# A change to a kernel

A Trainium2 kernel in Tile. Each change is traced through the code before it is run; then its result is given, and at the end why.

## The inputs

From the reference program:

~~~python
kernel_name = 'mk_xattn_seq_d1_seqx_r4_64a91f'
~~~

The reference program's inputs, by name, type and shape:

~~~text
x: float32 [16, 112, 320]
ctx_2048: float32 [16, 375, 512]
fside_S_0: float32 [112]
L0_xattn_W_q: float32 [320, 320]
L0_xattn_W_k: float32 [512, 320]
L0_xattn_W_v: float32 [512, 320]
L0_xattn_W_k_ip: float32 [512, 320]
L0_xattn_W_v_ip: float32 [512, 320]
L0_xattn_W_out: float32 [320, 320]
L0_xattn_b_out: float32 [320]
~~~

## The kernel

This version passes the check below.

~~~python
from contextlib import ExitStack
import concourse.bass as bass
import concourse.tile as tile
from concourse import mybir
from concourse.masks import make_identity
from concourse._compat import with_exitstack
F32 = mybir.dt.float32
F32R = mybir.dt.float32r
BF16 = mybir.dt.bfloat16
F16 = mybir.dt.float16
AF = mybir.ActivationFunctionType
ALU = mybir.AluOpType
AX = mybir.AxisListType
PSUM = bass.MemoryType.PSUM
S, C, E, H, DH = 112, 320, 512, 20, 16
TT, NI = 371, 4
TP = TT + 1
XW = NI + TP
EK = E // 128
HT = ((0, 0, 128, 0, 0, 8), (1, 0, 128, 64, 0, 8), (2, 0, 32, 0, 8, 2), (2, 32, 32, 64, 8, 2))
CK = ((0, 128), (1, 128), (2, 64))
T0 = (0, 116, 244)
TN = (116, 128, 127)
TE = (116, 244, 372)
US = 264
UO = DH + NI
UW = 2 * US + UO + TE[2]
MC = 4
LEAD = 10
STEP = 980.0
EPS = 1e-12
@with_exitstack
def xattn_kernel(ctx: ExitStack, tc: tile.TileContext, x, xT, cT, ipT, ipN, fs,
                 wq, wk, wv, wki, wvi, wo, bo, sel, msk, one, out):
    nc = tc.nc
    NB = x.shape[0]
    NH = NB * H
    NTOK = ipN.shape[0]
    pe, act, dve, pool, sp = nc.tensor, nc.scalar, nc.vector, nc.gpsimd, nc.sync
    cp = ctx.enter_context(tc.tile_pool(name="cp", bufs=1))
    p1 = ctx.enter_context(tc.tile_pool(name="p1", bufs=1))
    p2 = ctx.enter_context(tc.tile_pool(name="p2", bufs=2))
    p3 = ctx.enter_context(tc.tile_pool(name="p3", bufs=3))
    pn_pool = ctx.enter_context(tc.tile_pool(name="pn", bufs=LEAD + 2))
    psS = ctx.enter_context(tc.tile_pool(name="psS", bufs=2, space=PSUM))
    psT = ctx.enter_context(tc.tile_pool(name="psT", bufs=2, space=PSUM))
    psZ = ctx.enter_context(tc.tile_pool(name="psZ", bufs=2, space=PSUM))
    psM = psT
    psA = ctx.enter_context(tc.tile_pool(name="psA", bufs=2, space=PSUM))
    todo = {}
    now = [0]
    def at(delay, eng, fn):
        todo.setdefault((now[0] + delay, eng), []).append(fn)
    def run(eng):
        for fn in todo.pop((now[0], eng), []):
            fn()
    moves = []
    def restack(n=3):
        for _ in range(min(n, len(moves))):
            moves.pop(0)()
    def run_all():
        while todo:
            for eng in "avp":
                run(eng)
            restack(99)
            now[0] += 1
    class Chain:
        LAG = {"vv": 0, "va": 1, "vm": 2, "vp": 2, "av": 1, "am": 2, "aa": 0, "ma": 0, "mv": 0, "mm": 0,
               "pv": 2, "pp": 1, "pm": 1, "ap": 1, "mp": 1, "pa": 1}
        def __init__(self):
            self.ops, self.ready, self.last = [], 0, None
        def add(self, *ops):
            if not self.ops:
                self.last = None
            self.ops.extend(ops)
        def take(self, eng):
            if not self.ops or self.ops[0][0] != eng:
                return None
            if self.last and now[0] < self.last[1] + self.LAG[self.last[0] + eng]:
                return None
            op = self.ops.pop(0)
            op[1]()
            self.last = (eng, now[0])
            return op[2] if len(op) > 2 else 0
        def drain(self):
            while self.ops:
                self.ops.pop(0)[1]()
    mq, gq, dq = Chain(), Chain(), Chain()
    def trickle(n=1):
        for _ in range(n):
            for q in (mq, gq, dq):
                if q.take("v") is not None:
                    break
    def pA():
        return psA.tile([128, 512], F32, tag="A", name="pa")
    def pM():
        return psM.tile([128, 512], F32, tag="T", name="pm")
    def pcopy(dst, src):
        pool.tensor_scalar(dst, src, 1.0, 1.0, ALU.mult, ALU.mult)
    def slot(u):
        return u[:, 0:3 * US].rearrange("p (k w) -> p k w", w=US)[:, :, 0:DH]
    ident = cp.tile([128, 128], F32, name="ident")
    make_identity(nc, ident)
    identh = cp.tile([128, 128], F16, name="identh")
    dve.tensor_copy(identh, ident)
    half = cp.tile([128, H], F32, name="half")
    dve.memset(half, 0.5)
    KS = [cp.tile([128, H // 2, XW], F16, name=f"KS{i}") for i in range(2)]
    QS = [cp.tile([128, H // 2 * S + 16], F16, name=f"QS{i}") for i in range(2)]
    QV = [t[:, 0:H // 2 * S].rearrange("p (h s) -> p h s", s=S) for t in QS]
    PL = [cp.tile([128, 3, 128], BF16, name=f"PL{i}") for i in range(4)]
    U = [[cp.tile([128, 2, UW], F32R, name=f"U{i}{j}") for j in range(2)] for i in range(2)]
    Ub = [[cp.tile([128, UW], BF16, name=f"Ub{i}{j}") for j in range(2)] for i in range(2)]
    def ones(j):
        for p in (48, 112):
            sp.dma_start(KS[j][p:p + 3], one.rearrange("p (h t) -> p h t", t=XW))
    def fill_constants():
        for t in QS:
            dve.memset(t[:, H // 2 * S:], 0.0)
        for t in PL:
            dve.memset(t[:, :, S:128], 0.0)
        for i in range(2):
            dve.memset(U[i][0][:, :, UO + TE[0]:US].bitcast(F32), 0.0)
            dve.memset(Ub[i][0][:, UO + TE[0]:US], 0.0)
    def load(w, q=sp):
        rows, parts = w.shape[0], []
        for k in range(0, -(-rows // 128), 2):
            raw = p1.tile([128, 2, C], F32, tag="wraw", name="wraw", bufs=6)
            n = min(2, rows // 128 - k)
            if n > 0:
                q.dma_start(raw[:, 0:n], w[128 * k:128 * (k + n)].rearrange("(k p) c -> p k c", p=128))
                parts.append((raw[:, 0:n], k, k + n, 128))
            else:
                r = rows - 128 * k
                q.dma_start(raw[0:r, 0], w[128 * k:rows])
                parts.append((raw[0:r, 0:1], k, k + 1, r))
        return parts
    def parts_of(parts, nk, nm, engs):
        hi = cp.tile([128, nk, C], F32R, name=nm + "h")
        lo = cp.tile([128, nk, C], F32R, name=nm + "l")
        for j, (raw, k0, k1, p) in enumerate(parts):
            e = engs[j]
            act.copy(hi[0:p, k0:k1], raw)
            e.tensor_tensor(lo[0:p, k0:k1], raw, hi[0:p, k0:k1].bitcast(F32), ALU.subtract)
        return hi, lo
    fst = cp.tile([S, 1], F32, name="fst")
    bob = cp.tile([S, C], F32, name="bob")
    mskt = cp.tile([80, C], F32, name="mskt")
    iph = cp.tile([128, EK, NTOK], F32R, name="iph")
    ipl = cp.tile([128, EK, NTOK], F32R, name="ipl")
    kip = cp.tile([128, 3, 2, NTOK], F16, name="kip")
    vip = cp.tile([NTOK, C], F32, name="vip")
    def image_keys(ipTt, parts):
        for mt, m in CK:
            ps = pA()
            n = 0
            for raw, k0, k1, _ in parts:
                for k in range(k0, k1):
                    pe.matmul(ps[0:m, 0:NTOK], raw[:, k - k0, 128 * mt:128 * mt + m], ipTt[:, k], start=n == 0, stop=n == EK - 1)
                    n += 1
            act.copy(kip[0:m, mt, 0], ps[0:m, 0:NTOK])
            dve.tensor_tensor(kip[0:m, mt, 1], ps[0:m, 0:NTOK], kip[0:m, mt, 0], ALU.subtract)
    def image_norm(ipNt):
        ss = cp.tile([NTOK, 1], F32, name="ss")
        ipj = p2.tile([NTOK, E], F32, tag="V", name="ipj")
        dve.scalar_tensor_tensor(out=ipj, in0=ipNt, scalar=1.0, in1=ipNt, op0=ALU.mult, op1=ALU.mult, accum_out=ss)
        pool.tensor_tensor(ss, ss, half[0:NTOK, 0:1], ALU.pow)
        dve.tensor_scalar(ss, ss, EPS, None, ALU.max)
        dve.reciprocal(ss, ss)
        dve.tensor_scalar(ipj, ipNt, ss, None, ALU.mult)
        pt = pA()
        for k in range(EK):
            pe.transpose(pt[:, k * NTOK:(k + 1) * NTOK], ipj[:, k * 128:(k + 1) * 128], ident[0:NTOK, 0:NTOK])
        ptv = pt[:, 0:EK * NTOK].rearrange("p (k t) -> p k t", k=EK)
        act.copy(iph, ptv)
        dve.tensor_tensor(ipl, ptv, iph.bitcast(F32), ALU.subtract)
    def image_values(ipTt, parts):
        ps = pA()
        n = 0
        for raw, k0, k1, _ in parts:
            for k in range(k0, k1):
                pe.matmul(ps[0:NTOK, 0:C], ipTt[:, k], raw[:, k - k0], start=n == 0, stop=n == EK - 1)
                n += 1
        act.copy(vip, ps[0:NTOK, 0:C])
    V, QP, RAW, XR, XS = {}, {}, {}, {}, {}
    NM, LS, IPS, ZT, QQ, RL, N2 = {}, {}, {}, {}, {}, {}, {}
    PN, PF, PH, SP_, ZP, TPs = {}, {}, {}, {}, {}, {}
    ready = set()
    seen = {"T": -1, "Z": -1, "K": -1, "U": -1, "M": -1}
    def fetch_ctx(b):
        for k in range(EK):
            raw = p1.tile([128, TP], F32, tag="craw", name="craw", bufs=4)
            sp.dma_start(raw, cT[b, 128 * k:128 * k + 128])
            RAW[b, k] = raw
    def fetch_x(g):
        w = min(2, NB - 2 * g) * S
        raw = p1.tile([128, 3, 2 * S], F32, tag="xr", name="xr")
        sp.dma_start(raw[:, 0:2, 0:w], xT[0:256, 2 * g * S:2 * g * S + w].rearrange("(k p) t -> p k t", p=128))
        sp.dma_start(raw[0:64, 2, 0:w], xT[256:320, 2 * g * S:2 * g * S + w])
        XR[g] = raw
    def qsplit(g):
        w = min(2, NB - 2 * g) * S
        raw = XR.pop(g)
        xh = p1.tile([128, 3, 2 * S], F32R, tag="xh", name="xh")
        xl = p1.tile([128, 3, 2 * S], F32R, tag="xl", name="xl")
        XS[g] = xh, xl
        for k0, k1, p in ((0, 2, 128), (2, 3, 64)):
            at(0, "a", lambda k0=k0, k1=k1, p=p: act.copy(xh[0:p, k0:k1, 0:w], raw[0:p, k0:k1, 0:w]))
            at(0, "v", lambda k0=k0, k1=k1, p=p: dve.tensor_tensor(
                xl[0:p, k0:k1, 0:w], raw[0:p, k0:k1, 0:w], xh[0:p, k0:k1, 0:w].bitcast(F32), ALU.subtract))
        at(0, "p", lambda: ready.add(("x", g)))
    open_ = [0]
    def close():
        open_[0] -= 1
    def qproj(g):
        w = min(2, NB - 2 * g) * S
        while ("x", g) not in ready:
            yield -1
        xh, xl = XS.pop(g)
        QP[g] = qp = p1.tile([128, 3, 2, 2 * S], F16, tag="qp", name="qp")
        for mt, m in CK:
            while open_[0] > 1:
                yield -1
            open_[0] += 1
            ps = pA()
            n = 0
            for k, p in CK:
                for a, b in ((WQh, xh), (WQl, xh), (WQh, xl)):
                    pe.matmul(ps[0:m, 0:w], a[0:p, k, 128 * mt:128 * mt + m], b[0:p, k, 0:w], start=n == 0, stop=n == 8)
                    n += 1
                    yield 105
            def evac(mt=mt, m=m, ps=ps):
                q1, q2 = (qp[0:m, mt, j, 0:w] for j in range(2))
                at(0, "a", lambda: act.activation(q1, ps[0:m, 0:w], AF.Copy, scale=0.25))
                at(0, "v", lambda: dve.scalar_tensor_tensor(out=q2, in0=ps[0:m, 0:w], scalar=0.25, in1=q1,
                                                            op0=ALU.mult, op1=ALU.subtract))
                at(0, "v", close)
            evac()
    def qstack(b):
        qp, c0 = QP[b // 2], (b % 2) * S
        assert seen["T"] >= H * (b - 1) - 1
        for mt, p0, n, r0, h0, nh in HT:
            for r, c in enumerate((0, 0, 1)):
                moves.append(lambda mt=mt, p0=p0, n=n, r=r0 + 16 * r, c=c, h0=h0, nh=nh: sp.dma_start(
                    out=QV[b % 2][r:r + 16, h0:h0 + nh], in_=qp[p0:p0 + n, mt, c, c0:c0 + S]))
    XX = {}
    def split(b, k):
        if k == 0:
            XX[b] = (p2.tile([128, EK, XW], F32R, tag="Xh", name="Xh"), p2.tile([128, EK, XW], F32R, tag="Xl", name="Xl"))
        Xh, Xl = XX[b]
        raw = RAW.pop((b, k))
        e, n = ((pool, "p") if k % 2 else (dve, "v"))
        at(0, "a", lambda: act.copy(Xh[:, k, NI:XW], raw))
        at(0, n, lambda: e.tensor_tensor(Xl[:, k, NI:XW], raw, Xh[:, k, NI:XW].bitcast(F32), ALU.subtract))
        if k == 0:
            at(0, "a", lambda: act.copy(Xh[:, :, 0:NI], iph[:, :, NI * b:NI * b + NI]))
            at(0, "v", lambda: dve.tensor_copy(Xl[:, :, 0:NI], ipl[:, :, NI * b:NI * b + NI].bitcast(F32)))
        at(0, "p", lambda: ready.add((b, k)))
        if k == EK - 1 and b + 1 < NB:
            at(2, "p", lambda: fetch_ctx(b + 1))
    def kvg(b):
        while seen["T"] < H * (b - 1) - 1:
            yield -1
        Xh, Xl = XX.pop(b)
        if b > 0:
            qstack(b)
        for mt, m in CK:
            while open_[0] > 1:
                yield -1
            open_[0] += 1
            ps = pA()
            n = 0
            for k in range(EK):
                while (b, k) not in ready:
                    yield -1
                for a, x_ in ((WKh, Xh), (WKl, Xh), (WKh, Xl)):
                    pe.matmul(ps[0:m, 0:TP], a[:, k, 128 * mt:128 * mt + m], x_[:, k, NI:XW], start=n == 0, stop=n == 11)
                    n += 1
                    yield 158
            def evac(mt=mt, m=m, ps=ps):
                kp = p2.tile([128, 2, XW], F16, tag="kp", name="kp")
                k1, k2 = (kp[0:m, j, NI:XW] for j in range(2))
                def stack():
                    assert seen["T"] >= H * (b - 1) - 1
                    for mt_, p0, n, r0, h0, nh in HT:
                        if mt_ != mt:
                            continue
                        for r, c in ((0, 0), (2, 0), (1, 1)):
                            moves.append(lambda p0=p0, n=n, r=r0 + 16 * r, c=c, h0=h0, nh=nh: sp.dma_start(
                                out=KS[b % 2][r:r + 16, h0:h0 + nh, :], in_=kp[p0:p0 + n, c, :]))
                    if mt == 2:
                        moves.append(lambda: seen.update(K=b))
                at(0, "a", lambda: act.copy(k1, ps[0:m, 0:TP]))
                at(0, "v", lambda: dve.tensor_tensor(k2, ps[0:m, 0:TP], k1, ALU.subtract))
                at(0, "v", close)
                at(0, "v", lambda: dve.tensor_copy(kp[0:m, :, 0:NI], kip[0:m, mt, :, NI * b:NI * b + NI]))
                at(0, "p", stack)
            evac()
        while seen["Z"] < H * (b - 1) - 1:
            yield -1
        V[b] = Vt = p2.tile([128, 3, C], F32, tag="V", name="V")
        u, ub = U[b % 2][0], Ub[b % 2][0]
        if b + 1 < NB:
            split(b + 1, 0)
        for t in range(3):
            if t == 1 and b % 2 and b + 1 < NB:
                qsplit((b + 1) // 2)
            if t == 2 and b % 2 and b + 1 < NB:
                yield from qproj((b + 1) // 2)
                if b + 3 < NB:
                    at(2, "p", lambda: fetch_x((b + 3) // 2))
            c0, w = NI + T0[t], NI + TE[t]
            while open_[0] > 1:
                yield -1
            open_[0] += 1
            ps = pA()
            n = 0
            for k in range(EK):
                for a, x_ in ((Xh, Xh), (Xh, Xl), (Xl, Xh)):
                    pe.matmul(ps[:, 0:w], a[:, k, c0:c0 + 128], x_[:, k, 0:w], start=n == 0, stop=n == 11)
                    n += 1
                    yield max(w / 2.4, 107)
            def evac(t=t, c0=c0, w=w, ps=ps):
                s0 = US * t + DH
                hi, lo = u[:, 0, s0:s0 + w], u[:, 1, s0:s0 + w]
                for (d0, d1, sc) in ((0, c0, 1.0), (c0, w, 0.5)):
                    at(0, "a", lambda d0=d0, d1=d1, sc=sc: act.activation(hi[:, d0:d1], ps[:, d0:d1], AF.Copy, scale=sc))
                    at(0, "v", lambda d0=d0, d1=d1, sc=sc: dve.scalar_tensor_tensor(
                        out=lo[:, d0:d1], in0=ps[:, d0:d1], scalar=sc, in1=hi[:, d0:d1].bitcast(F32),
                        op0=ALU.mult, op1=ALU.subtract))
                at(0, "v", close)
                at(1, "p", lambda: pcopy(ub[:, s0:s0 + w], hi.bitcast(F32)))
            evac()
            while open_[0] > 1:
                yield -1
            open_[0] += 1
            ps = pA()
            n = 0
            for k in range(EK):
                for a, x_ in ((Xh, WVh), (Xh, WVl), (Xl, WVh)):
                    pe.matmul(ps[:, 0:C], a[:, k, c0:c0 + 128], x_[:, k], start=n == 0, stop=n == 11)
                    n += 1
                    yield 135
            at(0, "a", lambda t=t, ps=ps: act.copy(Vt[:, t], ps[:, 0:C]))
            at(0, "a", close)
            if b + 1 < NB:
                split(b + 1, t + 1)
        def last():
            slots_hi(H * b)
            slots_lo(H * b)
            pool.dma_start(out=U[b % 2][1], in_=u)
            sp.dma_start(out=Ub[b % 2][1], in_=ub)
            seen["U"] = b
        at(1, "p", last)
    def scores_mm(i):
        b, h = divmod(i, H)
        SP_[i] = ps = psS.tile([128, 512], F32, tag="S", name="pss")
        r0, h2 = 64 * (h % 2), h // 2
        pe.matmul(ps[:, 0:NI + TT], QS[b % 2][r0:r0 + 48, h2 * S:h2 * S + 128], KS[b % 2][r0:r0 + 48, h2, 0:NI + TT],
                  start=True, stop=True)
    def scores_max(i):
        b, h = divmod(i, H)
        if h == 0:
            NM[b] = p3.tile([S, H], F32, tag="nm", name="nm")
            LS[b] = p3.tile([S, H], F32, tag="ls", name="ls")
        dve.tensor_reduce(NM[b][:, h:h + 1], SP_[i][0:S, NI:NI + TT], AX.X, ALU.max, negate=True)
        if h % MC == MC - 1:
            max_rows(i)
    def scores_ip(i):
        b, h = divmod(i, H)
        if h == 0:
            IPS[b] = p3.tile([S, H, NI], F32, tag="ips", name="ips")
        act.copy(IPS[b][:, h], SP_[i][0:S, 0:NI])
    def scores_exp(i):
        b, h = divmod(i, H)
        PN[i] = pn = pn_pool.tile([S, TP], F32, tag="pn", name="pn")
        act.activation(pn[:, 0:TT], SP_.pop(i)[0:S, NI:NI + TT], AF.Exp, bias=NM[b][:, h:h + 1],
                       accum_out=LS[b][:, h:h + 1])
    def max_rows(i):
        b, h = divmod(i, H)
        h0 = h - MC + 1
        nmv = NM[b][:, h0:h0 + MC].rearrange("p (i t) -> p t i", t=2)
        m3 = p2.tile([S, 2, 3, MC // 2], F16, tag="m3", name="m3")
        r = p2.tile([S, 2, MC // 2], F32, tag="mr", name="mr")
        mT = p2.tile([3 * MC, S], F16, tag="mT", name="mT")
        box = []
        def tr():
            box.append(psM.tile([128, 1024], F16, tag="T", name="pm"))
            pe.transpose(box[0][0:3 * MC, 0:S], m3.rearrange("p t j i -> p (t j i)"), identh[0:S, 0:S])
        def ev():
            act.copy(mT, box[0][0:3 * MC, 0:S])
            for t in range(2):
                sp.dma_start(out=QV[b % 2][64 * t + 48:64 * t + 51, h0 // 2:(h0 + MC) // 2],
                             in_=mT[3 * MC // 2 * t:3 * MC // 2 * (t + 1)])
            seen["M"] = i
        mq.add(("v", lambda: dve.tensor_copy(m3[:, :, 0], nmv)),
               ("v", lambda: dve.tensor_tensor(r, nmv, m3[:, :, 0], ALU.subtract)),
               ("v", lambda: dve.tensor_copy(m3[:, :, 1], r)),
               ("v", lambda: dve.tensor_tensor(m3[:, :, 2], r, m3[:, :, 1], ALU.subtract)),
               ("m", tr, 100), ("a", ev))
    def probs_mm(i):
        b, h = divmod(i, H)
        assert seen["M"] >= i
        seen["T"] = i
        r0, h2 = 64 * (h % 2), h // 2
        TPs[i] = pt = psT.tile([128, 512], F32, tag="T", name="pt")
        for k in range(3):
            pe.matmul(pt[:, k * S:(k + 1) * S], KS[b % 2][r0:r0 + 51, h2, NI + T0[k]:NI + T0[k] + 128],
                      QV[b % 2][r0:r0 + 51, h2], start=True, stop=True)
    def probs_exp(i):
        PF[i] = pf = p2.tile([128, 3, S], F32, tag="pf", name="pf", bufs=3)
        act.activation(pf, TPs.pop(i)[:, 0:3 * S].rearrange("p (k s) -> p k s", k=3), AF.Exp)
    def probs_hi(i):
        ph = p2.tile([128, 3, S], F32R, tag="ph", name="ph", bufs=4)
        dve.tensor_copy(ph, PF[i])
        PH[i] = (ph, PL[i % 4])
    def probs_lo(i):
        ph, pl = PH[i]
        pool.tensor_tensor(pl[:, :, 0:S], PF.pop(i), ph.bitcast(F32), ALU.subtract)
    def slots_hi(i):
        b, h = divmod(i, H)
        u, ub = U[b % 2][i % 2], Ub[b % 2][i % 2]
        vs = V[b][:, :, DH * h:DH * h + DH]
        act.copy(slot(u[:, 0]), vs)
        act.copy(slot(ub), vs)
    def slots_lo(i):
        b, h = divmod(i, H)
        u = U[b % 2][i % 2]
        vs = V[b][:, :, DH * h:DH * h + DH]
        pool.tensor_tensor(slot(u[:, 1]), vs, slot(u[:, 0]).bitcast(F32), ALU.subtract)
    PLAN = (("l", 2), ("h0", 2), ("h0", 0), ("l", 1), ("h1", 2), ("h0", 1), ("h1", 1), ("h1", 0), ("l", 0))
    def mix_mm(i):
        b, h = divmod(i, H)
        ph, pl = PH.pop(i)
        seen["Z"] = i
        u, ub = U[b % 2][i % 2], Ub[b % 2][i % 2]
        ZP[i] = z = psZ.tile([128, 512], F32, tag="Z", name="pz")
        for n, (kind, k) in enumerate(PLAN):
            w, kk, c0 = UO + TE[k], TN[k], US * k
            st, sto = n == 0, n == len(PLAN) - 1
            if kind == "l":
                pe.matmul(z[:, 0:w], pl[0:kk, k], ub[0:kk, c0:c0 + w], start=st, stop=sto)
            else:
                pe.matmul(z[0:S, 0:w], ph[0:kk, k], u[0:kk, int(kind[1]), c0:c0 + w], start=st, stop=sto)
    def mix_out(i):
        b, h = divmod(i, H)
        if h == 0:
            QQ[b] = p2.tile([S, H], F32, tag="qq", name="qq")
        z = ZP.pop(i)
        jk = p1.tile([S, TT], BF16, tag="jk", name="jk")
        dve.scalar_tensor_tensor(out=jk, in0=z[0:S, UO:UO + TT], scalar=1.0, in1=PN.pop(i)[:, 0:TT],
                                 op0=ALU.mult, op1=ALU.mult, accum_out=QQ[b][:, h:h + 1])
        if h % 5 == 4:
            norm(b, h - 4)
    def mix_text(i):
        b, h = divmod(i, H)
        if h == 0:
            ZT[b] = p2.tile([S, H, UO], F32, tag="zt", name="zt")
        dve.tensor_copy(ZT[b][:, h], ZP[i][0:S, 0:UO])
    def norm(b, h0):
        if h0 == 0:
            RL[b] = p2.tile([S, H], F32, tag="rl", name="rl")
            N2[b] = p2.tile([S, H], F32, tag="n2", name="n2")
        hs = slice(h0, h0 + 5)
        rl, n2, ls, qq = RL[b][:, hs], N2[b][:, hs], LS[b][:, hs], QQ[b][:, hs]
        gq.add(("v", lambda: dve.reciprocal(rl, ls)),
               ("v", lambda: dve.scalar_tensor_tensor(out=n2, in0=qq, scalar=2.0, in1=rl, op0=ALU.mult, op1=ALU.mult)),
               ("v", lambda: dve.tensor_tensor(n2, n2, rl, ALU.mult)),
               ("v", lambda: dve.tensor_scalar(n2, n2, 0.0, None, ALU.max)),
               ("p", lambda: pool.tensor_tensor(n2, n2, half[0:S, 0:5], ALU.pow)))
    def finish(b):
        zt, ips, rl, n2 = ZT.pop(b), IPS.pop(b), RL.pop(b), N2.pop(b)
        fu = p2.tile([S, H, NI], F32, tag="fu", name="fu")
        m4 = p2.tile([S, H], F32, tag="m4", name="m4")
        xt = p1.tile([S, C], F32, tag="xt", name="xt")
        at_ = p1.tile([S, H, DH], F32, tag="at", name="at")
        atf = at_.rearrange("p h d -> p (h d)")
        selt = p1.tile([NTOK, 80], F32, tag="selt", name="selt")
        vbd = p1.tile([80, C], F32, tag="vbd", name="vbd")
        pipT = p1.tile([80, S], F32, tag="pipT", name="pipT")
        ah = p1.tile([128, 3, S], F32R, tag="ah", name="ah")
        al = p1.tile([128, 3, S], F32R, tag="al", name="al")
        ps = {}
        def bc(t, n):
            return t.unsqueeze(2).to_broadcast((S, H, n))
        sp.dma_start(selt, sel[:, 80 * b:80 * b + 80])
        sp.dma_start(xt, x[b])
        def start():
            dve.tensor_tensor(at_, zt[:, :, 0:DH], bc(rl, DH), ALU.mult)
        def vmm():
            ps["v"] = pM()
            pe.matmul(ps["v"][0:80, 0:C], selt, vip, start=True, stop=True)
        def tr1():
            ps["t"] = pM()
            pe.transpose(ps["t"][0:80, 0:S], fu.rearrange("p h n -> p (h n)"), ident[0:S, 0:S])
        def imm():
            ps["i"] = pM()
            pe.matmul(ps["i"][0:S, 0:C], pipT, vbd, start=True, stop=True)
        def tr2():
            ps["a"] = pM()
            for k, p in CK:
                pe.transpose(ps["a"][0:p, k * S:(k + 1) * S], atf[:, 128 * k:128 * k + p], ident[0:S, 0:S])
        def src(k0, k1, p):
            return ps["a"][0:p, k0 * S:k1 * S].rearrange("p (k s) -> p k s", s=S)
        def ahi():
            act.copy(ah[:, 0:2], src(0, 2, 128))
            act.copy(ah[0:64, 2:3], src(2, 3, 64))
        def alo(k0, k1, p):
            dve.tensor_tensor(al[0:p, k0:k1], src(k0, k1, p), ah[0:p, k0:k1].bitcast(F32), ALU.subtract)
        def omm():
            ps["o"] = pM()
            n = 0
            for a, w in ((ah, WOh), (ah, WOl), (al, WOh)):
                for k, p in CK:
                    pe.matmul(ps["o"][0:S, 0:C], a[0:p, k], w[0:p, k], start=n == 0, stop=n == 8)
                    n += 1
        def end():
            dve.tensor_tensor(xt, ps["o"][0:S, 0:C], xt, ALU.add)
            sp.dma_start(out[b], xt)
        tt, ts = dve.tensor_tensor, dve.tensor_scalar
        dq.add(
            ("v", start),
            ("m", vmm, 540),
            ("v", lambda: tt(vbd, ps["v"][0:80, 0:C], mskt, ALU.mult)),
            ("v", lambda: ts(n2, n2, EPS, None, ALU.max)),
            ("v", lambda: dve.reciprocal(n2, n2)),
            ("v", lambda: dve.scalar_tensor_tensor(out=n2, in0=n2, scalar=0.5, in1=rl, op0=ALU.mult, op1=ALU.mult)),
            ("v", lambda: tt(fu, zt[:, :, DH:UO], bc(n2, NI), ALU.mult)),
            ("v", lambda: tt(fu, fu, ips, ALU.add)),
            ("v", lambda: dve.tensor_reduce(m4, fu, AX.X, ALU.max)),
            ("v", lambda: tt(fu, fu, bc(m4, NI), ALU.subtract)),
            ("a", lambda: act.activation(fu, fu, AF.Exp)),
            ("v", lambda: dve.tensor_reduce(m4, fu, AX.X, ALU.add)),
            ("v", lambda: dve.reciprocal(m4, m4)),
            ("v", lambda: ts(m4, m4, fst, None, ALU.mult)),
            ("v", lambda: tt(fu, fu, bc(m4, NI), ALU.mult)),
            ("p", lambda: pool.tensor_tensor(xt, xt, bob, ALU.add)),
            ("m", tr1, 110),
            ("a", lambda: act.copy(pipT, ps["t"][0:80, 0:S])),
            ("m", imm, 540),
            ("v", lambda: tt(atf, ps["i"][0:S, 0:C], atf, ALU.add)),
            ("m", tr2, 340),
            ("a", ahi),
            ("v", lambda: alo(0, 2, 128)),
            ("v", lambda: alo(2, 3, 64)),
            ("m", omm, 1200),
            ("v", end),
        )
    warm = Ub[1][1][:, 0:512]
    dve.memset(warm, 0.0)
    pw = psZ.tile([128, 512], F32, tag="Z", name="pw")
    for _ in range(12):
        pe.matmul(pw, warm[:, 0:128], warm, start=True, stop=True)
    fetch_x(0)
    rq = load(wq)
    ipTt = p1.tile([128, EK, NTOK], F32, tag="ah", name="ipTt")
    pool.dma_start(ipTt, ipT.rearrange("(k p) t -> p k t", p=128))
    rki = load(wki, pool)
    fetch_ctx(0)
    rk = load(wk)
    ipNt = p2.tile([NTOK, E], F32, tag="V", name="ipNt")
    pool.dma_start(ipNt, ipN)
    fill_constants()
    qsplit(0)
    run_all()
    WQh, WQl = parts_of(rq, 3, "wq", (dve, dve))
    for _ in qproj(0):
        run_all()
    qstack(0)
    ones(0)
    if NB > 2:
        fetch_x(1)
    image_keys(ipTt, rki)
    rv = load(wv)
    WKh, WKl = parts_of(rk, 4, "wk", (dve, pool))
    image_norm(ipNt)
    for k in range(EK):
        split(0, k)
    run_all()
    g0 = kvg(0)
    for _ in range(37):
        next(g0)
        run_all()
    WVh, WVl = parts_of(rv, 4, "wv", (dve, pool))
    for t, src_ in ((fst, fs), (bob, bo.to_broadcast((S, C))), (mskt, msk)):
        pool.dma_start(t, src_)
    rvi = load(wvi)
    ro = load(wo)
    for _ in g0:
        run_all()
    run_all()
    ones(1)
    image_values(ipTt, rvi)
    WOh, WOl = parts_of(ro, 3, "wo", (pool, pool))
    def prep_all():
        for b in range(1, NB):
            yield from kvg(b)
    a_gen = prep_all()
    for j in range(min(LEAD, NH)):
        scores_mm(j)
        scores_max(j)
        scores_ip(j)
        scores_exp(j)
        if j >= MC:
            mq.drain()
    for j in range(2):
        probs_mm(j)
        probs_exp(j)
        probs_hi(j)
        probs_lo(j)
    def force(what, b):
        if seen[what] < b:
            while seen[what] < b:
                if next(a_gen, -1) < 0:
                    for key in sorted(todo, key=lambda k: (k[0], "avp".index(k[1]))):
                        for fn in todo.pop(key):
                            fn()
                    restack(99)
    credit = 0.0
    base = now[0]
    for i in range(NH + LEAD):
        now[0] = base + i
        if i >= NH and not dq.ops:
            break
        b, h = divmod(i, H)
        if i < NH:
            if h == 0:
                force("U", b)
            credit += STEP
            while credit > 0:
                c = next(a_gen, -1)
                if c < 0:
                    credit = min(credit, 0.0)
                    break
                credit -= c
            c = dq.take("m")
            if c is not None:
                credit -= c
            mix_mm(i)
            if i + 2 < NH:
                probs_mm(i + 2)
            if i + LEAD < NH:
                force("K", (i + LEAD) // H)
                scores_mm(i + LEAD)
            mq.take("m")
        else:
            dq.take("m")
        mq.take("a")
        if h + 1 < H and i < NH:
            slots_hi(i + 1)
        if 0 < i and i + LEAD - 1 < NH:
            scores_ip(i + LEAD - 1)
            scores_exp(i + LEAD - 1)
        run("a")
        if i + 2 < NH:
            probs_exp(i + 2)
        dq.take("a")
        trickle()
        if i < NH:
            mix_text(i)
            mix_out(i)
        trickle()
        if i + 2 < NH:
            probs_hi(i + 2)
        trickle()
        if i + LEAD < NH:
            scores_max(i + LEAD)
        trickle()
        run("v")
        trickle()
        if h + 1 < H and i < NH:
            slots_lo(i + 1)
        if i + 2 < NH:
            probs_lo(i + 2)
        run("p")
        restack()
        gq.take("p") is None and dq.take("p")
        if i < NH and h == H - 1:
            assert not dq.ops, len(dq.ops)
            gq.drain()
            finish(b)
    dq.drain()
def _layout(inputs):
    import numpy as np
    x = np.asarray(inputs["x"])
    ctx_ = np.asarray(inputs["ctx_2048"])
    NB = x.shape[0]
    g = lambda n: np.asarray(inputs["L0_xattn_" + n])
    text = ctx_[:, 0:TT]
    ip = ctx_[:, TT:].reshape(NB * NI, E)
    cT = np.concatenate([text, text[:, 0:TP - TT]], axis=1).transpose(0, 2, 1)
    perm = []
    for hs in (range(0, 16, 2), range(1, 16, 2), (16, 18), (17, 19)):
        perm += [h * DH + d for d in range(DH) for h in hs]
    perm = np.array(perm)
    sel = np.zeros((NB * NI, NB * 80), np.float32)
    for b in range(NB):
        for h in range(H):
            for n in range(NI):
                sel[NI * b + n, 80 * b + NI * h + n] = 1.0
    msk = np.zeros((80, C), np.float32)
    for h in range(H):
        msk[NI * h:NI * h + NI, DH * h:DH * h + DH] = 1.0
    arrays = {
        "x": x, "xT": x.reshape(NB * S, C).T, "cT": cT, "ipT": ip.T, "ipN": ip,
        "fs": np.asarray(inputs["fside_S_0"]).reshape(S, 1),
        "wq": g("W_q")[:, perm], "wk": g("W_k")[:, perm], "wv": g("W_v"),
        "wki": g("W_k_ip")[:, perm], "wvi": g("W_v_ip"), "wo": g("W_out"),
        "bo": g("b_out").reshape(1, C), "sel": sel, "msk": msk,
        "one": np.ones((3, H // 2 * XW), np.float16),
    }
    return {k: np.ascontiguousarray(v) for k, v in arrays.items()}
def kernel(**inputs):
    import concourse.bacc as _bacc
    from concourse.bass_utils import run_bass_kernel_spmd as _run
    nc = _bacc.Bacc("TRN2", target_bir_lowering=False, num_devices=1)
    arrays = _layout(inputs)
    args = [nc.dram_tensor(f"in_{n}", a.shape, mybir.dt.from_np(a.dtype), kind="ExternalInput").ap()
            for n, a in arrays.items()]
    out = nc.dram_tensor("out_0", arrays["x"].shape, F32, kind="ExternalOutput").ap()
    with tile.TileContext(nc, schedule_with_timeline_sim=True) as tc:
        xattn_kernel(tc, *args, out)
    r = _run(nc, [{f"in_{n}": a for n, a in arrays.items()}], core_ids=[0])
    return r.results[0]["out_0"]
~~~

## The check

Each version is built for the chip and then run in the instruction-level simulator with its race detector on. The run must end, and the outputs must be finite and agree with the reference within bounds. A version can fail by a data race, a semaphore race, a deadlock, NaN or inf, wrong values, a read of memory that it has not written, or a refusal by the build. The simulator fills memory that was never written with NaN and refuses most reads of bytes that still belong to an earlier tile. Tile gives a tile its slot at its first write; tiles of one tag take their slots in the order in which the code first writes them, while other ready work may be reordered; a deadlock over slots is found when the kernel is built.

## Change 1, to the kernel above

~~~diff
--- before.py
+++ after.py
@@ -28,10 +28,13 @@
 MC = 4
 LEAD = 10
 STEP = 980.0
+KR = 64
+XO = C + KR
+PW = 372
 EPS = 1e-12
 @with_exitstack
 def xattn_kernel(ctx: ExitStack, tc: tile.TileContext, x, xT, cT, ipT, ipN, fs,
-                 wq, wk, wv, wki, wvi, wo, bo, sel, msk, one, out):
+                 wq, wk, wvk, wki, wvi, wo, bo, msk, one, out):
     nc = tc.nc
     NB = x.shape[0]
     NH = NB * H
@@ -41,7 +44,7 @@
     p1 = ctx.enter_context(tc.tile_pool(name="p1", bufs=1))
     p2 = ctx.enter_context(tc.tile_pool(name="p2", bufs=2))
     p3 = ctx.enter_context(tc.tile_pool(name="p3", bufs=3))
-    pn_pool = ctx.enter_context(tc.tile_pool(name="pn", bufs=LEAD + 2))
+    dram = ctx.enter_context(tc.tile_pool(name="dram", bufs=1, space=bass.MemoryType.DRAM))
     psS = ctx.enter_context(tc.tile_pool(name="psS", bufs=2, space=PSUM))
     psT = ctx.enter_context(tc.tile_pool(name="psT", bufs=2, space=PSUM))
     psZ = ctx.enter_context(tc.tile_pool(name="psZ", bufs=2, space=PSUM))
@@ -110,6 +113,8 @@
     QV = [t[:, 0:H // 2 * S].rearrange("p (h s) -> p h s", s=S) for t in QS]
     PL = [cp.tile([128, 3, 128], BF16, name=f"PL{i}") for i in range(4)]
     U = [[cp.tile([128, 2, UW], F32R, name=f"U{i}{j}") for j in range(2)] for i in range(2)]
+    XX = [[cp.tile([128, EK, XO + XW], F32R, name=f"XX{i}{j}") for j in range(2)] for i in range(2)]
+    PN = cp.tile([128, (LEAD + 2) * PW], F32, name="PN")
     Ub = [[cp.tile([128, UW], BF16, name=f"Ub{i}{j}") for j in range(2)] for i in range(2)]
     def ones(j):
         for p in (48, 112):
@@ -122,44 +127,51 @@
         for i in range(2):
             dve.memset(U[i][0][:, :, UO + TE[0]:US].bitcast(F32), 0.0)
             dve.memset(Ub[i][0][:, UO + TE[0]:US], 0.0)
-    def load(w, q=sp):
-        rows, parts = w.shape[0], []
-        for k in range(0, -(-rows // 128), 2):
-            raw = p1.tile([128, 2, C], F32, tag="wraw", name="wraw", bufs=6)
-            n = min(2, rows // 128 - k)
-            if n > 0:
-                q.dma_start(raw[:, 0:n], w[128 * k:128 * (k + n)].rearrange("(k p) c -> p k c", p=128))
-                parts.append((raw[:, 0:n], k, k + n, 128))
+    def load(w, o, q=sp, k0=0, k1=9):
+        rows, n = w.shape
+        parts = []
+        for k in range(k0, min(k1, -(-rows // 128)), 2):
+            m = min(2, rows // 128 - k)
+            raw = PN[:, o:o + 2 * n].rearrange("p (k c) -> p k c", c=n)
+            o += 2 * n
+            if m > 0:
+                q.dma_start(raw[:, 0:m], w[128 * k:128 * (k + m)].rearrange("(k p) c -> p k c", p=128))
+                parts.append((raw[:, 0:m], k, k + m, 128))
             else:
                 r = rows - 128 * k
                 q.dma_start(raw[0:r, 0], w[128 * k:rows])
                 parts.append((raw[0:r, 0:1], k, k + 1, r))
         return parts
-    def parts_of(parts, nk, nm, engs):
-        hi = cp.tile([128, nk, C], F32R, name=nm + "h")
-        lo = cp.tile([128, nk, C], F32R, name=nm + "l")
+    def parts_of(parts, hi, lo, engs):
         for j, (raw, k0, k1, p) in enumerate(parts):
             e = engs[j]
             act.copy(hi[0:p, k0:k1], raw)
             e.tensor_tensor(lo[0:p, k0:k1], raw, hi[0:p, k0:k1].bitcast(F32), ALU.subtract)
-        return hi, lo
+    WQh, WQl = (cp.tile([128, 3, C], F32R, name=f"wq{j}") for j in range(2))
+    WKh, WKl = (cp.tile([128, EK, 256], F32R, name=f"wk{j}") for j in range(2))
+    WOh, WOl = (cp.tile([128, 3, C], F32R, name=f"wo{j}") for j in range(2))
     fst = cp.tile([S, 1], F32, name="fst")
     bob = cp.tile([S, C], F32, name="bob")
     mskt = cp.tile([80, C], F32, name="mskt")
     iph = cp.tile([128, EK, NTOK], F32R, name="iph")
     ipl = cp.tile([128, EK, NTOK], F32R, name="ipl")
-    kip = cp.tile([128, 3, 2, NTOK], F16, name="kip")
-    vip = cp.tile([NTOK, C], F32, name="vip")
+    kip = cp.tile([128, 2, 2, NTOK], F16, name="kip")
+    kipr = cp.tile([128, NTOK], F16, name="kipr")
+    vipd = dram.tile([NTOK, C], F32, name="vipd")
     def image_keys(ipTt, parts):
-        for mt, m in CK:
+        for mt in range(3):
             ps = pA()
             n = 0
             for raw, k0, k1, _ in parts:
                 for k in range(k0, k1):
-                    pe.matmul(ps[0:m, 0:NTOK], raw[:, k - k0, 128 * mt:128 * mt + m], ipTt[:, k], start=n == 0, stop=n == EK - 1)
+                    pe.matmul(ps[:, 0:NTOK], raw[:, k - k0, 128 * mt:128 * mt + 128], ipTt[:, k], start=n == 0, stop=n == EK - 1)
                     n += 1
-            act.copy(kip[0:m, mt, 0], ps[0:m, 0:NTOK])
-            dve.tensor_tensor(kip[0:m, mt, 1], ps[0:m, 0:NTOK], kip[0:m, mt, 0], ALU.subtract)
+            if mt < 2:
+                act.copy(kip[:, mt, 0], ps[:, 0:NTOK])
+                dve.tensor_tensor(kip[:, mt, 1], ps[:, 0:NTOK], kip[:, mt, 0], ALU.subtract)
+            else:
+                act.copy(kipr, ps[:, 0:NTOK])
+                dve.tensor_tensor(kipr[KR:128], ps[KR:128, 0:NTOK], kipr[KR:128], ALU.subtract)
     def image_norm(ipNt):
         ss = cp.tile([NTOK, 1], F32, name="ss")
         ipj = p2.tile([NTOK, E], F32, tag="V", name="ipj")
@@ -181,12 +193,14 @@
             for k in range(k0, k1):
                 pe.matmul(ps[0:NTOK, 0:C], ipTt[:, k], raw[:, k - k0], start=n == 0, stop=n == EK - 1)
                 n += 1
+        vip = p1.tile([NTOK, C], F32, tag="vbd", name="vip")
         act.copy(vip, ps[0:NTOK, 0:C])
+        sp.dma_start(out=vipd, in_=vip)
     V, QP, RAW, XR, XS = {}, {}, {}, {}, {}
     NM, LS, IPS, ZT, QQ, RL, N2 = {}, {}, {}, {}, {}, {}, {}
-    PN, PF, PH, SP_, ZP, TPs = {}, {}, {}, {}, {}, {}
+    PF, PH, SP_, ZP, TPs = {}, {}, {}, {}, {}
     ready = set()
-    seen = {"T": -1, "Z": -1, "K": -1, "U": -1, "M": -1}
+    seen = {"T": -1, "Z": -1, "K": -1, "R": -1, "U": -1, "M": -1}
     def fetch_ctx(b):
         for k in range(EK):
             raw = p1.tile([128, TP], F32, tag="craw", name="craw", bufs=4)
@@ -243,11 +257,8 @@
             for r, c in enumerate((0, 0, 1)):
                 moves.append(lambda mt=mt, p0=p0, n=n, r=r0 + 16 * r, c=c, h0=h0, nh=nh: sp.dma_start(
                     out=QV[b % 2][r:r + 16, h0:h0 + nh], in_=qp[p0:p0 + n, mt, c, c0:c0 + S]))
-    XX = {}
     def split(b, k):
-        if k == 0:
-            XX[b] = (p2.tile([128, EK, XW], F32R, tag="Xh", name="Xh"), p2.tile([128, EK, XW], F32R, tag="Xl", name="Xl"))
-        Xh, Xl = XX[b]
+        Xh, Xl = (t[:, :, XO:XO + XW] for t in XX[b % 2])
         raw = RAW.pop((b, k))
         e, n = ((pool, "p") if k % 2 else (dve, "v"))
         at(0, "a", lambda: act.copy(Xh[:, k, NI:XW], raw))
@@ -261,10 +272,21 @@
     def kvg(b):
         while seen["T"] < H * (b - 1) - 1:
             yield -1
-        Xh, Xl = XX.pop(b)
+        XXh, XXl = XX[b % 2]
+        Xh, Xl = (t[:, :, XO:XO + XW] for t in XX[b % 2])
         if b > 0:
             qstack(b)
-        for mt, m in CK:
+        def stack(kps, mt, done):
+            assert seen["T"] >= H * (b - 1) - 1
+            for mt_, p0, n, r0, h0, nh in HT:
+                if mt_ != mt:
+                    continue
+                for r, c in ((0, 0), (2, 0), (1, 1)):
+                    moves.append(lambda p0=p0, n=n, r=r0 + 16 * r, c=c, h0=h0, nh=nh: sp.dma_start(
+                        out=KS[b % 2][r:r + 16, h0:h0 + nh, :], in_=kps[c][p0:p0 + n]))
+            if done:
+                moves.append(lambda: seen.update({done: b}))
+        for mt in range(2):
             while open_[0] > 1:
                 yield -1
             open_[0] += 1
@@ -274,31 +296,22 @@
                 while (b, k) not in ready:
                     yield -1
                 for a, x_ in ((WKh, Xh), (WKl, Xh), (WKh, Xl)):
-                    pe.matmul(ps[0:m, 0:TP], a[:, k, 128 * mt:128 * mt + m], x_[:, k, NI:XW], start=n == 0, stop=n == 11)
+                    pe.matmul(ps[:, 0:TP], a[:, k, 128 * mt:128 * mt + 128], x_[:, k, NI:XW], start=n == 0, stop=n == 11)
                     n += 1
                     yield 158
-            def evac(mt=mt, m=m, ps=ps):
+            def evac(mt=mt, ps=ps):
                 kp = p2.tile([128, 2, XW], F16, tag="kp", name="kp")
-                k1, k2 = (kp[0:m, j, NI:XW] for j in range(2))
-                def stack():
-                    assert seen["T"] >= H * (b - 1) - 1
-                    for mt_, p0, n, r0, h0, nh in HT:
-                        if mt_ != mt:
-                            continue
-                        for r, c in ((0, 0), (2, 0), (1, 1)):
-                            moves.append(lambda p0=p0, n=n, r=r0 + 16 * r, c=c, h0=h0, nh=nh: sp.dma_start(
-                                out=KS[b % 2][r:r + 16, h0:h0 + nh, :], in_=kp[p0:p0 + n, c, :]))
-                    if mt == 2:
-                        moves.append(lambda: seen.update(K=b))
-                at(0, "a", lambda: act.copy(k1, ps[0:m, 0:TP]))
-                at(0, "v", lambda: dve.tensor_tensor(k2, ps[0:m, 0:TP], k1, ALU.subtract))
+                k1, k2 = (kp[:, j, NI:XW] for j in range(2))
+                at(0, "a", lambda: act.copy(k1, ps[:, 0:TP]))
+                at(0, "v", lambda: dve.tensor_tensor(k2, ps[:, 0:TP], k1, ALU.subtract))
                 at(0, "v", close)
-                at(0, "v", lambda: dve.tensor_copy(kp[0:m, :, 0:NI], kip[0:m, mt, :, NI * b:NI * b + NI]))
-                at(0, "p", stack)
+                at(0, "v", lambda: dve.tensor_copy(kp[:, :, 0:NI], kip[:, mt, :, NI * b:NI * b + NI]))
+                at(0, "p", lambda: stack([kp[:, j] for j in range(2)], mt, "K" if mt else None))
             evac()
         while seen["Z"] < H * (b - 1) - 1:
             yield -1
         V[b] = Vt = p2.tile([128, 3, C], F32, tag="V", name="V")
+        krt = p1.tile([128, 3, 2 * KR], F16, tag="krt", name="krt")
         u, ub = U[b % 2][0], Ub[b % 2][0]
         if b + 1 < NB:
             split(b + 1, 0)
@@ -310,39 +323,36 @@
                 if b + 3 < NB:
                     at(2, "p", lambda: fetch_x((b + 3) // 2))
             c0, w = NI + T0[t], NI + TE[t]
-            while open_[0] > 1:
-                yield -1
-            open_[0] += 1
-            ps = pA()
-            n = 0
-            for k in range(EK):
-                for a, x_ in ((Xh, Xh), (Xh, Xl), (Xl, Xh)):
-                    pe.matmul(ps[:, 0:w], a[:, k, c0:c0 + 128], x_[:, k, 0:w], start=n == 0, stop=n == 11)
-                    n += 1
-                    yield max(w / 2.4, 107)
-            def evac(t=t, c0=c0, w=w, ps=ps):
-                s0 = US * t + DH
-                hi, lo = u[:, 0, s0:s0 + w], u[:, 1, s0:s0 + w]
-                for (d0, d1, sc) in ((0, c0, 1.0), (c0, w, 0.5)):
-                    at(0, "a", lambda d0=d0, d1=d1, sc=sc: act.activation(hi[:, d0:d1], ps[:, d0:d1], AF.Copy, scale=sc))
-                    at(0, "v", lambda d0=d0, d1=d1, sc=sc: dve.scalar_tensor_tensor(
-                        out=lo[:, d0:d1], in0=ps[:, d0:d1], scalar=sc, in1=hi[:, d0:d1].bitcast(F32),
-                        op0=ALU.mult, op1=ALU.subtract))
+            for o, e in ((0, XO + w),) if t == 0 else ((XO, XO + w), (0, XO)):
+                while open_[0] > 1:
+                    yield -1
+                open_[0] += 1
+                ps = pA()
+                n = 0
+                for k in range(EK):
+                    for a, x_ in ((Xh, XXh), (Xh, XXl), (Xl, XXh)):
+                        pe.matmul(ps[:, 0:e - o], a[:, k, c0:c0 + 128], x_[:, k, o:e], start=n == 0, stop=n == 11)
+                        n += 1
+                        yield max((e - o) / 2.4, 107)
+                def values(ps=ps):
+                    kr = krt[:, t, 0:KR]
+                    at(0, "a", lambda t=t: act.copy(Vt[:, t], ps[:, 0:C]))
+                    at(0, "a", lambda: act.copy(kr, ps[:, C:XO]))
+                    at(0, "v", lambda t=t: dve.tensor_tensor(krt[:, t, KR:2 * KR], ps[:, C:XO], kr, ALU.subtract))
+                def gram(t=t, c0=c0, w=w, ps=ps[:, XO - o:e - o]):
+                    s0 = US * t + DH
+                    hi, lo = u[:, 0, s0:s0 + w], u[:, 1, s0:s0 + w]
+                    for (d0, d1, sc) in ((0, c0, 1.0), (c0, w, 0.5)):
+                        at(0, "a", lambda d0=d0, d1=d1, sc=sc: act.activation(hi[:, d0:d1], ps[:, d0:d1], AF.Copy, scale=sc))
+                        at(0, "v", lambda d0=d0, d1=d1, sc=sc: dve.scalar_tensor_tensor(
+                            out=lo[:, d0:d1], in0=ps[:, d0:d1], scalar=sc, in1=hi[:, d0:d1].bitcast(F32),
+                            op0=ALU.mult, op1=ALU.subtract))
+                    at(1, "p", lambda: pcopy(ub[:, s0:s0 + w], hi.bitcast(F32)))
+                if o == 0:
+                    values()
+                if e > XO:
+                    gram()
                 at(0, "v", close)
-                at(1, "p", lambda: pcopy(ub[:, s0:s0 + w], hi.bitcast(F32)))
-            evac()
-            while open_[0] > 1:
-                yield -1
-            open_[0] += 1
-            ps = pA()
-            n = 0
-            for k in range(EK):
-                for a, x_ in ((Xh, WVh), (Xh, WVl), (Xl, WVh)):
-                    pe.matmul(ps[:, 0:C], a[:, k, c0:c0 + 128], x_[:, k], start=n == 0, stop=n == 11)
-                    n += 1
-                    yield 135
-            at(0, "a", lambda t=t, ps=ps: act.copy(Vt[:, t], ps[:, 0:C]))
-            at(0, "a", close)
             if b + 1 < NB:
                 split(b + 1, t + 1)
         def last():
@@ -352,6 +362,20 @@
             sp.dma_start(out=Ub[b % 2][1], in_=ub)
             seen["U"] = b
         at(1, "p", last)
+        at(0, "v", lambda: ready.add(("kr", b)))
+        while ("kr", b) not in ready or open_[0] > 1:
+            yield -1
+        open_[0] += 1
+        ps = psA.tile([128, 1024], F16, tag="A", name="pa")
+        for t in range(3):
+            pe.transpose(ps[:, T0[t]:TE[t]], krt[0:TE[t] - T0[t], t], identh[0:TE[t] - T0[t], 0:TE[t] - T0[t]])
+            yield 55
+        krp = p2.tile([128, 2, XW], F16, tag="kp", name="kp")[:, 0]
+        at(0, "a", lambda: act.copy(krp[:, NI:XW], ps[:, 0:TP]))
+        at(0, "v", close)
+        at(0, "v", lambda: dve.tensor_copy(krp[:, 0:NI], kipr[:, NI * b:NI * b + NI]))
+        at(0, "p", lambda: stack([krp[0:KR], krp[KR:128]], 2, "R"))
+        yield 0
     def scores_mm(i):
         b, h = divmod(i, H)
         SP_[i] = ps = psS.tile([128, 512], F32, tag="S", name="pss")
@@ -371,10 +395,12 @@
         if h == 0:
             IPS[b] = p3.tile([S, H, NI], F32, tag="ips", name="ips")
         act.copy(IPS[b][:, h], SP_[i][0:S, 0:NI])
+    def pn(i):
+        o = i % (LEAD + 2) * PW
+        return PN[0:S, o:o + TT]
     def scores_exp(i):
         b, h = divmod(i, H)
-        PN[i] = pn = pn_pool.tile([S, TP], F32, tag="pn", name="pn")
-        act.activation(pn[:, 0:TT], SP_.pop(i)[0:S, NI:NI + TT], AF.Exp, bias=NM[b][:, h:h + 1],
+        act.activation(pn(i), SP_.pop(i)[0:S, NI:NI + TT], AF.Exp, bias=NM[b][:, h:h + 1],
                        accum_out=LS[b][:, h:h + 1])
     def max_rows(i):
         b, h = divmod(i, H)
@@ -448,7 +474,7 @@
             QQ[b] = p2.tile([S, H], F32, tag="qq", name="qq")
         z = ZP.pop(i)
         jk = p1.tile([S, TT], BF16, tag="jk", name="jk")
-        dve.scalar_tensor_tensor(out=jk, in0=z[0:S, UO:UO + TT], scalar=1.0, in1=PN.pop(i)[:, 0:TT],
+        dve.scalar_tensor_tensor(out=jk, in0=z[0:S, UO:UO + TT], scalar=1.0, in1=pn(i),
                                  op0=ALU.mult, op1=ALU.mult, accum_out=QQ[b][:, h:h + 1])
         if h % 5 == 4:
             norm(b, h - 4)
@@ -475,7 +501,6 @@
         xt = p1.tile([S, C], F32, tag="xt", name="xt")
         at_ = p1.tile([S, H, DH], F32, tag="at", name="at")
         atf = at_.rearrange("p h d -> p (h d)")
-        selt = p1.tile([NTOK, 80], F32, tag="selt", name="selt")
         vbd = p1.tile([80, C], F32, tag="vbd", name="vbd")
         pipT = p1.tile([80, S], F32, tag="pipT", name="pipT")
         ah = p1.tile([128, 3, S], F32R, tag="ah", name="ah")
@@ -483,13 +508,10 @@
         ps = {}
         def bc(t, n):
             return t.unsqueeze(2).to_broadcast((S, H, n))
-        sp.dma_start(selt, sel[:, 80 * b:80 * b + 80])
+        sp.dma_start(vbd, vipd[NI * b:NI * b + NI].unsqueeze(0).to_broadcast((H, NI, C)))
         sp.dma_start(xt, x[b])
         def start():
             dve.tensor_tensor(at_, zt[:, :, 0:DH], bc(rl, DH), ALU.mult)
-        def vmm():
-            ps["v"] = pM()
-            pe.matmul(ps["v"][0:80, 0:C], selt, vip, start=True, stop=True)
         def tr1():
             ps["t"] = pM()
             pe.transpose(ps["t"][0:80, 0:S], fu.rearrange("p h n -> p (h n)"), ident[0:S, 0:S])
@@ -520,8 +542,7 @@
         tt, ts = dve.tensor_tensor, dve.tensor_scalar
         dq.add(
             ("v", start),
-            ("m", vmm, 540),
-            ("v", lambda: tt(vbd, ps["v"][0:80, 0:C], mskt, ALU.mult)),
+            ("p", lambda: pool.tensor_tensor(vbd, vbd, mskt, ALU.mult)),
             ("v", lambda: ts(n2, n2, EPS, None, ALU.max)),
             ("v", lambda: dve.reciprocal(n2, n2)),
             ("v", lambda: dve.scalar_tensor_tensor(out=n2, in0=n2, scalar=0.5, in1=rl, op0=ALU.mult, op1=ALU.mult)),
@@ -552,18 +573,18 @@
     for _ in range(12):
         pe.matmul(pw, warm[:, 0:128], warm, start=True, stop=True)
     fetch_x(0)
-    rq = load(wq)
+    rq = load(wq, 0)
     ipTt = p1.tile([128, EK, NTOK], F32, tag="ah", name="ipTt")
     pool.dma_start(ipTt, ipT.rearrange("(k p) t -> p k t", p=128))
-    rki = load(wki, pool)
+    rki = load(wki, 960, pool)
     fetch_ctx(0)
-    rk = load(wk)
+    rk = load(wk, 2496)
     ipNt = p2.tile([NTOK, E], F32, tag="V", name="ipNt")
     pool.dma_start(ipNt, ipN)
     fill_constants()
     qsplit(0)
     run_all()
-    WQh, WQl = parts_of(rq, 3, "wq", (dve, dve))
+    parts_of(rq, WQh, WQl, (dve, dve))
     for _ in qproj(0):
         run_all()
     qstack(0)
@@ -571,27 +592,29 @@
     if NB > 2:
         fetch_x(1)
     image_keys(ipTt, rki)
-    rv = load(wv)
-    WKh, WKl = parts_of(rk, 4, "wk", (dve, pool))
+    rv = load(wvk, 3520, k1=2) + load(wvk, 0, k0=2)
+    parts_of(rk, WKh, WKl, (dve, pool))
     image_norm(ipNt)
     for k in range(EK):
         split(0, k)
     run_all()
     g0 = kvg(0)
-    for _ in range(37):
+    for _ in range(25):
         next(g0)
         run_all()
-    WVh, WVl = parts_of(rv, 4, "wv", (dve, pool))
+    parts_of(rv, XX[0][0][:, :, 0:XO], XX[0][1][:, :, 0:XO], (dve, pool))
     for t, src_ in ((fst, fs), (bob, bo.to_broadcast((S, C))), (mskt, msk)):
         pool.dma_start(t, src_)
-    rvi = load(wvi)
-    ro = load(wo)
+    rvi = load(wvi, 960)
+    ro = load(wo, 2496)
     for _ in g0:
         run_all()
     run_all()
+    for j in range(2):
+        pool.dma_start(out=XX[1][j][:, :, 0:XO], in_=XX[0][j][:, :, 0:XO])
     ones(1)
     image_values(ipTt, rvi)
-    WOh, WOl = parts_of(ro, 3, "wo", (pool, pool))
+    parts_of(ro, WOh, WOl, (pool, pool))
     def prep_all():
         for b in range(1, NB):
             yield from kvg(b)
@@ -640,7 +663,7 @@
             if i + 2 < NH:
                 probs_mm(i + 2)
             if i + LEAD < NH:
-                force("K", (i + LEAD) // H)
+                force("R" if (i + LEAD) % H >= 16 else "K", (i + LEAD) // H)
                 scores_mm(i + LEAD)
             mq.take("m")
         else:
@@ -693,20 +716,16 @@
     for hs in (range(0, 16, 2), range(1, 16, 2), (16, 18), (17, 19)):
         perm += [h * DH + d for d in range(DH) for h in hs]
     perm = np.array(perm)
-    sel = np.zeros((NB * NI, NB * 80), np.float32)
-    for b in range(NB):
-        for h in range(H):
-            for n in range(NI):
-                sel[NI * b + n, 80 * b + NI * h + n] = 1.0
     msk = np.zeros((80, C), np.float32)
     for h in range(H):
         msk[NI * h:NI * h + NI, DH * h:DH * h + DH] = 1.0
     arrays = {
         "x": x, "xT": x.reshape(NB * S, C).T, "cT": cT, "ipT": ip.T, "ipN": ip,
         "fs": np.asarray(inputs["fside_S_0"]).reshape(S, 1),
-        "wq": g("W_q")[:, perm], "wk": g("W_k")[:, perm], "wv": g("W_v"),
-        "wki": g("W_k_ip")[:, perm], "wvi": g("W_v_ip"), "wo": g("W_out"),
-        "bo": g("b_out").reshape(1, C), "sel": sel, "msk": msk,
+        "wq": g("W_q")[:, perm], "wk": g("W_k")[:, perm[0:256]],
+        "wvk": np.concatenate([g("W_v"), g("W_k")[:, perm[256:]]], axis=1),
+        "wki": g("W_k_ip")[:, np.concatenate([perm, perm[256:]])], "wvi": g("W_v_ip"), "wo": g("W_out"),
+        "bo": g("b_out").reshape(1, C), "msk": msk,
         "one": np.ones((3, H // 2 * XW), np.float16),
     }
     return {k: np.ascontiguousarray(v) for k, v in arrays.items()}
~~~

### Trace

1. The diff, hunk by hunk.
- Constants `KR`, `XO` = 384, `PW` = 372; the arguments lose `sel`, and `wv` becomes `wvk`.
- `pn_pool` goes; a DRAM pool comes.
- New `cp` tiles: `XX` (four, each [128, 4, 760] F32R) and `PN` [128, 4464].
- `load` stages weights in column ranges of `PN`; `parts_of` fills tiles it is given; `WK` narrows to 256 columns; `kipr` and DRAM `vipd` are new.
- `image_keys` computes three full 128-column groups; `vip` takes tag `vbd` and goes to `vipd`.
- `split` writes `XX[b % 2]` columns 384:760.
- `kvg` has two key groups, merges V and remainder keys with the gram product, then transposes `krt` (tags `A`, `kp`).
- `pn(i)` slices `PN`; `finish` fetches `vbd` by DMA and masks it on Pool.
- Start-up: load offsets change, `range(37)` becomes `range(25)`, V weights go to `XX[0]`, and are copied to `XX[1]`. `force` gains "R". `_layout` follows.

2. Does SBUF still fit? Per partition, added: `XX` 4 x 12160 = 48640 and `krt` 768, together 49408. Removed: `wraw` 15360, `Xh`/`Xl` 24064, `WV` 10240, `WK` 2048, `vip` 1280, `selt` 320, together 53312; `PN` equals the old pool before padding, 17856. The net is a drop of about 3.9 KB before padding and the smaller `kip` change.

3. Do the staging ranges in `PN` clash? `wq` uses 0:960, `wki` (384 wide) 960:2496, `wk` (256 wide) 2496:3520, the first half of `wvk` 3520:4288, its second half 0:768, `wvi` 960:2240, `wo` 2496:3456. All lie inside 4464. A reuse such as `wvk` over `wq` is emitted after the readers of `wq` in `parts_of`, and Tile's access history orders a write after earlier reads of the same bytes. Score slots of 372 come later still, with index `i % 12` against a lead of 10, so slot reuse follows the `mix_out` read or is ordered behind it.

4. Are the matmul shapes legal? For t = 0, `e - o` = 384 + 120 = 504; t = 1 gives 248 and 384; t = 2 gives 376 and 384. All fit one 512-column bank, as the Trainium skill's PSUM page demands. `gram` takes `ps[:, 384:504]` or `ps[:, 0:w]`; `values` takes 0:320 and 320:384. The closures bind `ps`, `t` and `kr` per call, so late binding does not bite.

5. Do the remainder keys land correctly? `krt` holds hi in 0:64 and lo in 64:128; the transposes write `ps` columns 0:116, 116:244, 244:372 of an F16 bank. Counts are even and starts are multiples of 4 bytes, which is the case where the PSUM page says each element lands in place. `krp` rows 0:64 and 64:128 then match `kipr`, whose duplicate columns come from `perm[256:]` repeated. `HT` entries with mt = 2 use p0 = 0 and 32, inside 64 rows.

6. Can "K" be announced too soon? `seen["K"]` is set after mt = 1, covering heads 0 to 15; heads 16 to 19 use `h2` 8 and 9, and `force("R" ...)` covers exactly them. `ready.add(("kr", b))` is queued after the split operations on the "v" list, so the transposes are emitted after `krt` is filled. In `force`, the generator's next step yields -1 or ends, and the todo list is flushed, so "R" is reached.

7. Does the longer `dq` chain trip `assert not dq.ops`? By hand: start at h = 0, Pool mask at 2, the seven vector steps over 4 to 6 (with `mq` and `gq` taking trickles), exp at 7, four vector steps at 8, Pool add at 10, `tr1` at 11, `imm` 13, `tr2` 15, `alo` 16, `omm` and `end` 18. The list is empty at h = 19.

8. Who writes `XX[0][j][:, :, 0:384]` before its first read? The only writer is `parts_of(rv, XX[0][0][:, :, 0:XO], XX[0][1][:, :, 0:XO], (dve, pool))`; `split` writes columns 384 and up, and `fill_constants` does not touch `XX`. The call sits after `for _ in range(25): next(g0); run_all()`. The question is where the generator stands after 25 steps.

9. Trip by trip. For b = 0 the first wait is `-1 < -21`, false. `run_all()` beforehand ran all `split(0, k)`, so every `(0, k)` is ready, and the pending close from `qproj` ran too: `open_` = 0. Step 1 opens mt = 0 (`open_` = 1) and yields after its first matmul; step 12 yields after its last. Step 13 queues the evacuation, opens mt = 1 with `open_` = 2, issues a matmul and yields; `run_all` closes one, leaving 1. Step 24 yields after the 24th key matmul, 2 x 4 x 3.

10. Step 25 resumes past that yield: it queues `evac()`, passes the "Z" wait (-1 < -21 is false), and runs `split(1, 0)`, whose `RAW` entry exists because `run_all` ran `fetch_ctx(1)`. At t = 0, `(o, e)` = (0, 504). `open_` is 1, so `while open_[0] > 1` does not stop it. It issues `pe.matmul(ps[:, 0:504], Xh[:, 0, 4:132], XXh[:, 0, 0:504], ...)` and only then yields.

11. That operand includes `XX[0][0]` columns 0:384 of k = 0. `parts_of(rv, ...)` is emitted after this matmul, so Tile sees a read followed by a write and keeps it that way; no dependency can bring the weights forward. In the old code the 37th step likewise issued one matmul, but a gram product over `Xh` alone, and V came 12 steps later. Merging V into the t = 0 product removed that distance while the count kept its extra step.

12. Is the region perhaps written by something else? `warm` lies in `Ub[1][1]`, and the `XX[1]` copies come later and target `XX[1]`. No printed line covers it, so the bytes are unwritten when read on every schedule.

13. Remaining: `vbd` reads `vipd` behind the `vip` store through a tracked DRAM tile, and the Pool mask uses only SBUF operands. The float32r copies go out from the Pool queue, where the DMA page permits a cast.

14. Weighing: the accesses of steps 2 to 7 and 13 close, so the build should go through. The matmul of step 10 certainly reads 384 never-written columns, and if the read were let through, their NaN would spread into V of head tile 0. The forecast is a read of unwritten memory, with NaN as its alternative symptom.

Verdict before the run: it reads memory that it has not written, or goes out of bounds (chance of passing: 4 in 100).

### Result

The version read memory that it had not written, or went out of bounds.

~~~text
RuntimeError: Attempt to read data for sbuf tensor XX00_102 (id: 21) accessed memory that's partially uninitialized
~~~

## Trying a fix

Step 10 found this fault: `XX00_102` in the message is `XX[0][0]`, whose columns 0:384 the 25th step reads before `parts_of(rv, ...)`. A repair must emit that call first; stopping after the 24 key matmuls of step 9 does so without touching the merged product.

~~~diff
--- before.py
+++ after.py
@@ -600,5 +600,5 @@
     run_all()
     g0 = kvg(0)
-    for _ in range(25):
+    for _ in range(24):
         next(g0)
         run_all()
~~~

After 24 steps the generator rests at the last key matmul, so both weight halves are emitted before the t = 0 product, and Tile orders the read behind them. No tile, slot or column range changes. The build already went through, but the run stopped early: a wrong value in the remainder keys, in the copies to `XX[1]` or in the broadcast `vbd` could still show. The traced layouts agree, so a pass is likely. Chance of passing: 87 in 100.

The patched version passed the check.

The run confirms the order of the 24 key steps and the weight writes; the patched version was not run on a chip. It cures the fault and keeps the merged product. In the trace, `parts_of(rv, ...)` now comes before the second `evac()` and `split(1, 0)` as well. Moving that call ahead of the loop would serve too. Staging, `vbd` and the key split passed with it, but were not tested alone.

## Why change 1 failed

The rule that decides the case, no read of unwritten memory, comes from the message; Tile keeps a read that is traced before a write of the same bytes ahead of that write. Before the change the extra start-up step was harmless, because its operands were only `Xh` and the first V product came 12 steps later.

On a chip (not run) the first k = 0 term would likely use stale SBUF bytes, spoiling V and the remainder keys of token tile 0, block 0.

The trace in hindsight. The forecast was right, and steps 8 to 11 decided it. Recounting gives the same numbers: SBUF 49408 added against 53312 removed, staging inside 4464, widths 504, 248, 376 and 384.

One label and one side claim are false. Step 14 says "V of head tile 0"; `t` indexes token tiles through `T0` and `Vt[:, t]` spans all heads, and columns 320:384 feed `krt` as well. Step 6 says that in `force` the generator's next step yields -1 or ends; when a later block remains, the step after the last `yield 0` of `kvg(b)` goes on into `kvg(b + 1)`, whose "T" wait is already met, and can yield 158. The flush comes at a later -1, so "R" is still reached.

The result settles the read itself. The patched version, which differs from the failing one only in `range(24)`, bears out for this check the space, the staging reuse, the longer `dq` chain and the "K"/"R" split.

To carry over. When two products are merged inside a generator that start-up code advances by a fixed number of `next` calls, recount what the last call traces past its previous yield, and check that every byte which the instructions traced there read already has a writer in the trace.
